# A change to a kernel

A Trainium2 kernel in Tile for eight cores. Each change is traced through the code before it is run; then its result is given, and at the end why.

## The reference

~~~python
import numpy as np
import jax
import jax.numpy as jnp
def _softmax(x, axis=-1):
    return jax.nn.softmax(x, axis=axis)
def _gelu(x):
    return jax.nn.gelu(x, approximate=True)
def _silu(x):
    return jax.nn.silu(x)
def _sigmoid(x):
    return jax.nn.sigmoid(x)
def _layernorm(x, axis=-1, eps=1e-05):
    m = jnp.mean(x, axis=axis, keepdims=True)
    v = jnp.var(x, axis=axis, keepdims=True)
    return (x - m) / jnp.sqrt(v + eps)
def _scatter_add(tgt, idx, src, axis=0):
    return tgt.at[idx].add(src)
def _segment_sum(src, seg, n):
    return jax.ops.segment_sum(src, seg, n)
kernel_name = 'mk_sandwich_d1_jaxref_r8_66b27e'
def setup_float32(seed: int=0):
    np.random.seed(seed)
    _w = jnp.asarray
    def _L0_attn_setup():
        import jax, jax.numpy as jnp
        import numpy as np
        H = 16
        HD = 64
        W = 128
        G = 32
        EPS = 1e-06
        NEG = -1e+30
        key = jax.random.key(0)
        ks = jax.random.split(key, 7)
        B, S, D = (1, 1024, 128)
        inner = H * HD
        s = 0.02
        return {'x': jax.random.normal(ks[0], (B, S, D), jnp.float32), 'norm_w': jnp.ones((D,), jnp.float32), 'w_q': jax.random.normal(ks[1], (D, inner), jnp.float32) * s, 'w_k': jax.random.normal(ks[2], (D, inner), jnp.float32) * s, 'w_v': jax.random.normal(ks[3], (D, inner), jnp.float32) * s, 'w_out': jax.random.normal(ks[4], (inner, D), jnp.float32) * s, 'scorer_w': jax.random.normal(ks[5], (D, 1), jnp.float32) * s, 'scorer_b': jnp.zeros((1,), jnp.float32)}
    _L0_attn_in = _L0_attn_setup()
    def _L0_ffn_setup():
        import jax, jax.numpy as jnp
        import numpy as np
        NUM_EXPERTS = 8
        CAPACITY = 80
        key = jax.random.key(0)
        ks = jax.random.split(key, 5)
        D, E, F = (128, NUM_EXPERTS, 512)
        inputs = jax.random.normal(ks[0], (2, 256, D), dtype=jnp.float32)
        gate_w = jax.random.normal(ks[1], (D, E), dtype=jnp.float32) * 0.02
        gate_b = jnp.zeros((E,), dtype=jnp.float32)
        w1 = jax.random.normal(ks[2], (E, D, F), dtype=jnp.float32) * 0.02
        b1 = jnp.zeros((E, F), dtype=jnp.float32)
        w2 = jax.random.normal(ks[3], (E, F, D), dtype=jnp.float32) * 0.02
        b2 = jnp.zeros((E, D), dtype=jnp.float32)
        return {'inputs': inputs, 'gate_w': gate_w, 'gate_b': gate_b, 'w1': w1, 'b1': b1, 'w2': w2, 'b2': b2}
    _L0_ffn_in = _L0_ffn_setup()
    _d = {'L0_attn_x': _L0_attn_in['x'], 'L0_attn_norm_w': _L0_attn_in['norm_w'], 'L0_attn_w_q': _L0_attn_in['w_q'], 'L0_attn_w_k': _L0_attn_in['w_k'], 'L0_attn_w_v': _L0_attn_in['w_v'], 'L0_attn_w_out': _L0_attn_in['w_out'], 'L0_attn_scorer_w': _L0_attn_in['scorer_w'], 'L0_attn_scorer_b': _L0_attn_in['scorer_b'], 'L0_ffn_gate_w': _L0_ffn_in['gate_w'], 'L0_ffn_gate_b': _L0_ffn_in['gate_b'], 'L0_ffn_w1': _L0_ffn_in['w1'], 'L0_ffn_b1': _L0_ffn_in['b1'], 'L0_ffn_w2': _L0_ffn_in['w2'], 'L0_ffn_b2': _L0_ffn_in['b2']}
    _x0 = _d['L0_attn_x']
    _d['L0_attn_x'] = jax.random.normal(jax.random.fold_in(jax.random.key(0), 1), (1, 2048, 128), dtype=_x0.dtype)
    del _x0
    return _d
def reference_float32(L0_attn_x, L0_attn_norm_w, L0_attn_w_q, L0_attn_w_k, L0_attn_w_v, L0_attn_w_out, L0_attn_scorer_w, L0_attn_scorer_b, L0_ffn_gate_w, L0_ffn_gate_b, L0_ffn_w1, L0_ffn_b1, L0_ffn_w2, L0_ffn_b2):
    def _L0_attn_ref(x, norm_w, w_q, w_k, w_v, w_out, scorer_w, scorer_b):
        import jax, jax.numpy as jnp
        import numpy as np
        H = 16
        HD = 64
        W = 128
        G = 32
        EPS = 1e-06
        NEG = -1e+30
        B, S, D = x.shape
        h = x * jax.lax.rsqrt(jnp.mean(x * x, axis=-1, keepdims=True) + EPS) * norm_w
        def proj(w):
            return jnp.einsum('bsd,de->bse', h, w).reshape(B, S, H, HD).transpose(0, 2, 1, 3)
        q, k, v = (proj(w_q), proj(w_k), proj(w_v))
        scale = HD ** (-0.5)
        nW = S // W
        qw = q.reshape(B, H, nW, W, HD)
        kw = k.reshape(B, H, nW, W, HD)
        vw = v.reshape(B, H, nW, W, HD)
        ll = jnp.einsum('bhnqd,bhnkd->bhnqk', qw, kw) * scale
        cm = jnp.tril(jnp.ones((W, W), bool))
        ll = jnp.where(cm, ll, NEG).reshape(B, H, S, W)
        scores = (jnp.einsum('bsd,do->bso', h, scorer_w) + scorer_b)[..., 0]
        _, idx = jax.lax.top_k(scores, G)
        kg = jnp.take_along_axis(k, idx[:, None, :, None], axis=2)
        vg = jnp.take_along_axis(v, idx[:, None, :, None], axis=2)
        lg = jnp.einsum('bhsd,bhgd->bhsg', q, kg) * scale
        pos = jnp.arange(S)
        gmask = idx[:, None, None, :] <= pos[None, None, :, None]
        lg = jnp.where(gmask, lg, NEG)
        attn = jax.nn.softmax(jnp.concatenate([ll, lg], axis=-1), axis=-1)
        a_loc = attn[..., :W].reshape(B, H, nW, W, W)
        o = jnp.einsum('bhnqk,bhnkd->bhnqd', a_loc, vw).reshape(B, H, S, HD)
        o = o + jnp.einsum('bhsg,bhgd->bhsd', attn[..., W:], vg)
        o = o.transpose(0, 2, 1, 3).reshape(B, S, H * HD)
        return x + jnp.einsum('bse,ed->bsd', o, w_out)
    def _L0_ffn_ref(inputs, gate_w, gate_b, w1, b1, w2, b2):
        import jax, jax.numpy as jnp
        import numpy as np
        NUM_EXPERTS = 8
        CAPACITY = 80
        D = inputs.shape[-1]
        tokens = inputs.reshape(-1, D)
        logits = tokens @ gate_w + gate_b
        probs = jax.nn.softmax(logits, axis=-1)
        expert_idx = jnp.argmax(probs, axis=-1)
        mask1 = jax.nn.one_hot(expert_idx, NUM_EXPERTS, dtype=jnp.float32)
        pos = jnp.sum(jnp.cumsum(mask1, axis=0) * mask1, axis=-1) - 1.0
        pos = pos.astype(jnp.int32)
        keep = (pos < CAPACITY).astype(jnp.float32)
        gate_prob = jnp.sum(probs * mask1, axis=-1)
        pos_oh = jax.nn.one_hot(pos, CAPACITY, dtype=jnp.float32)
        sec_mask = mask1[:, :, None] * pos_oh[:, None, :] * keep[:, None, None]
        combine_weights = sec_mask * gate_prob[:, None, None]
        dispatch = jnp.einsum('nec,nd->ecd', sec_mask, tokens)
        h = jax.nn.gelu(jnp.einsum('ecd,edf->ecf', dispatch, w1) + b1[:, None, :])
        expert_out = jnp.einsum('ecf,efd->ecd', h, w2) + b2[:, None, :]
        out = jnp.einsum('nec,ecd->nd', combine_weights, expert_out)
        return out.reshape(inputs.shape)
    x = L0_attn_x
    x = x + _layernorm(_L0_attn_ref(_layernorm(x, axis=-1), L0_attn_norm_w, L0_attn_w_q, L0_attn_w_k, L0_attn_w_v, L0_attn_w_out, L0_attn_scorer_w, L0_attn_scorer_b), axis=-1)
    x = x + _layernorm(_L0_ffn_ref(_layernorm(x, axis=-1), L0_ffn_gate_w, L0_ffn_gate_b, L0_ffn_w1, L0_ffn_b1, L0_ffn_w2, L0_ffn_b2), axis=-1)
    return x
_drawn_inputs = setup_float32
def setup_float32(seed=0):
    import zlib
    import numpy as np
    out = dict(_drawn_inputs(seed))
    spreads = {'L0_attn_norm_w': (1.0, 0.2),
     'L0_ffn_gate_b': (0.0, 0.1),
     'L0_ffn_b1': (0.0, 0.1),
     'L0_ffn_b2': (0.0, 0.1)}
    factors = {'L0_attn_w_q': 3.087, 'L0_attn_w_k': 3.775}
    for name, (base, spread) in spreads.items():
        noise = np.random.default_rng([zlib.crc32(name.encode()), seed]).standard_normal(out[name].shape)
        drawn = base * np.exp(spread * noise) if base else spread * noise
        out[name] = jnp.asarray(drawn.astype(out[name].dtype))
    for name, factor in factors.items():
        out[name] = (out[name] * factor).astype(out[name].dtype)
    return out
def setup_inputs():
    return {k: jnp.asarray(v).astype(jnp.bfloat16) for k, v in setup_float32(0).items()}
def reference(**inputs):
    out = reference_float32(**{k: v.astype(jnp.float32) for k, v in inputs.items()})
    return jax.tree.map(lambda v: v.astype(jnp.bfloat16), out)
~~~

## The kernel

This version passes the check below. Parts that the changes do not touch are left out, as marked.

~~~python
import concourse.bass as bass
from concourse import mybir
F32 = mybir.dt.float32
F16 = mybir.dt.float16
BF = mybir.dt.bfloat16
I32 = mybir.dt.int32
ALU = mybir.AluOpType
ACTF = mybir.ActivationFunctionType
AX = mybir.AxisListType
GROUPS = [list(range(8))]
NEG = -1.0e30
RL_LO = 1.0 / 6.0e4
RL_HI = 1.0 / 0.05
TINY = 1.1754943508222875e-38
def input_shard_spec():
    return {"L0_attn_x": (None, ("core_a", "core_b", "hbm"), None)}
def kernel(tc, ins, outs):
    nc = tc.nc
    v, s, g, pe, sp = nc.vector, nc.scalar, nc.gpsimd, nc.tensor, nc.sync
    x = ins["L0_attn_x"][0]
    out = outs[0]
    with tc.sbuf_pool(name="sb", bufs=1) as sb, \
         tc.psum_pool(name="pa", bufs=3) as pa, \
         tc.psum_pool(name="pb", bufs=2) as pb, \
         tc.manual_schedule(engines={mybir.EngineType.PE, mybir.EngineType.Activation, mybir.EngineType.DVE}):
        def T(shape, dt, name):
            return sb.tile(shape, dt, name=name)
        def PA(shape, dt=F32):
            return pa.tile(shape, dt, name="A", tag="A")
        def PB(shape, dt=F32):
            return pb.tile(shape, dt, name="B", tag="B")
        def mm(o_, l_, r_, start, stop=True):
            return pe.matmul(o_, lhsT=l_, rhs=r_, start=start, stop=stop, skip_group_check=True)
        xp = T([128, 2, 128], BF, "xp")
        sp.dma_start(out=xp[:], in_=x.rearrange("(p t) d -> p t d", t=2))
        nwc = T([128, 1], BF, "nwc")
        nwr = T([128, 128], BF, "nwr")
        swr = T([128, 128], BF, "swr")
        s.dma_start(out=nwr[:], in_=ins["L0_attn_norm_w"][:].unsqueeze(0).to_broadcast([128, 128]))
        sp.dma_start(out=swr[:], in_=ins["L0_attn_scorer_w"][:, :].rearrange("d o -> o d").to_broadcast([128, 128]))
        s.dma_start(out=nwc[:], in_=ins["L0_attn_norm_w"][:].unsqueeze(1))
        s.preload_act_table_set("natural_log_exp_and_others")
        gw = T([128, 8], BF, "gw")
        sp.dma_start(out=gw[:], in_=ins["L0_ffn_gate_w"][:, :])
        wk = T([128, 1024], BF, "wk")
        wq = T([128, 1024], BF, "wq")
# ... lines 47 to 50 left out
        gbr = T([128, 8], BF, "gbr")
        wob = T([128, 8, 128], BF, "wob")
        sp.dma_start(out=wob[:], in_=ins["L0_attn_w_out"][:, :].rearrange("(c p) d -> p c d", p=128))
        sp.dma_start(out=gbr[:], in_=ins["L0_ffn_gate_b"][:].unsqueeze(0).to_broadcast([128, 8]))
        b1 = T([128, 512], BF, "b1")
        b2 = T([80, 8, 128], BF, "b2")
        w1 = T([128, 8, 512], BF, "w1")
        w2 = T([128, 8, 4, 128], BF, "w2")
        eps5 = T([128, 1], F32, "eps5")
        g.memset(eps5[:], 1e-5)
        eps11 = T([128, 1], F32, "eps11")
        g.memset(eps11[:], 1e-11)
        warm_r = T([128, 512], F16, "warm_r")
        v.memset(warm_r[:], 0.0)
        one32 = T([128, 128], F32, "one32")
        v.memset(one32[:], 1.0)
        negt = T([128, 256], F32, "negt")
        v.memset(negt[:], -TINY)
        oneh = T([128, 128], F16, "oneh")
        v.memset(oneh[:], 1.0)
        oneb = T([128, 128], BF, "oneb")
        g.memset(oneb[:], 1.0)
        cand = T([16, 2, 66], F32, "cand")
        v.memset(cand[:], 0.0)
        kgbd = T([128, 8, 64], F16, "kgbd")
        v.memset(kgbd[:], 0.0)
        vg = T([128, 4, 65], F16, "vg")
        id32 = T([128, 128], F32, "id32")
        g.affine_select(out=id32[:], in_=one32[:], compare_op=ALU.is_equal, fill=0.0, base=0,
                        pattern=[[1, 128]], channel_multiplier=-1)
        idb = T([128, 128], BF, "idb")
        g.tensor_copy(out=idb[:], in_=id32[:])
        idh = T([128, 128], F16, "idh")
        g.tensor_copy(out=idh[:], in_=id32[:])
        tie = T([128, 2, 256], F32, "tie")
        for t in range(2):
            g.affine_select(out=tie[:, t], in_=negt[:], compare_op=ALU.is_gt, fill=0.0, base=t,
                            pattern=[[-1, 2], [-2, 128]], channel_multiplier=2)
        bias2 = T([128, 1], F32, "bias2")
        g.memset(bias2[:], 2.0)
        def iota32(shape, pattern, base, cm, name, dt=F32):
            t = T(shape, I32, name + "_i")
            g.iota(t[:], pattern=pattern, base=base, channel_multiplier=cm)
            f = T(shape, dt, name)
            g.tensor_copy(out=f[:], in_=t[:])
            return f
        z16 = T([128, 2, 129], F16, "z16")
        li_ = T([128, 2], I32, "li_")
        g.iota(li_[:], pattern=[[1, 2]], base=0, channel_multiplier=2)
        g.tensor_copy(out=z16[:, :, 128], in_=li_[:])
        slot4 = iota32([128, 4, 32], [[0, 4], [1, 32]], 0, 0, "slot4")
        pid_i = T([1, 1], I32, "pid_i")
        wp = PA([128, 512])
        for _ in range(8):
            mm(wp[:], warm_r[:, 0:128], warm_r[:], True)
        def rsqrt(dst, src, scale, bias, name):
            ln = T([128, 2], F32, name)
            s.activation(out=ln[:], in_=src, func=ACTF.Ln, scale=scale, bias=bias)
            s.activation(out=dst, in_=ln[:], func=ACTF.Exp, scale=-0.5)
            return ln
        def stats(src, name):
            st = T([128, 2, 6], F32, name + "_st")
            mv = T([128, 2, 2], F32, name + "_mv")
            for t in range(2):
                v.bn_stats(out=st[:, t], in_=src[:, t])
            for t in range(2):
                v.bn_aggr(out=mv[:, t], in_=st[:, t])
            return mv
        xTp = PA([128, 256], BF)
        for t in range(2):
            pe.transpose(xTp[:, t * 128:(t + 1) * 128], in_=xp[:, t], identity=idb[:])
        mvx = stats(xp, "xp")
        rz = T([128, 2], F32, "rz")
# ... lines 124 to 128 left out
        nmr = T([128, 2], F32, "nmr")
        jk = [T([128, 256], F32, "jk0"), T([128, 256], F32, "jk1")]
        dot = T([128, 2], F32, "dot")
        for t in range(2):
            v.scalar_tensor_tensor(out=jk[t][:, 0:128], in0=xp[:, t], scalar=mvx[:, t, 0:1], in1=ws[:], op0=ALU.subtract,
                                   op1=ALU.mult, accum_out=dot[:, t:t + 1])
            if t == 0:
                v.scalar_tensor_tensor(out=nmr[:], in0=mvx[:, :, 0], scalar=-1.0, in1=rz[:], op0=ALU.mult, op1=ALU.mult)
        sc = T([128, 2], F32, "sc")
        v.tensor_tensor(out=sc[:], in0=dot[:], in1=rz[:], op=ALU.mult)
        for t in range(2):
            s.activation(out=z16[:, t, 0:128], in_=xp[:, t], func=ACTF.Identity, scale=rz[:, t:t + 1], bias=nmr[:, t:t + 1])
        nw32 = T([128, 1], F32, "nw32")
        v.tensor_copy(out=nw32[:], in_=nwc[:])
        rp1 = PB([128, 256])
        for t in range(2):
            pe.transpose(rp1[:, t * 128:(t + 1) * 128], in_=sc[:, t:t + 1].to_broadcast([128, 128]), identity=id32[:])
        hTp = PB([128, 256], F16)
        for t in range(2):
            pe.transpose(hTp[:, t * 128:(t + 1) * 128], in_=z16[:, t, 0:128], identity=idh[:])
        hT = T([128, 256], F16, "hT")
        gw32 = T([128, 8], F32, "gw32")
        g.tensor_copy(out=gw32[:], in_=gw[:])
        s.activation(out=hT[:].rearrange("d (p t) -> d t p", t=2), in_=hTp[:].rearrange("d (t p) -> d t p", t=2),
                     func=ACTF.Copy, scale=nw32[:, 0:1])
        xT = T([128, 256], BF, "xT")
        s.copy(out=xT[:], in_=xTp[:])
        def ranks(rp, col, name):
            rk = T([128, 2], F32, name)
            for b in range(2):
                rk_i = v.scalar_tensor_tensor(out=jk[b][:].rearrange("p (t q) -> p t q", t=2), in0=rp, scalar=col(b),
                                              in1=tie[:, b].rearrange("p (t q) -> p t q", t=2), op0=ALU.subtract,
                                              op1=ALU.is_gt, accum_out=rk[:, b:b + 1])
            ranks.last = rk_i
            return rk
        pid = g.partition_id()
        g.store(pid_i[0:1, 0:1], pid)
        for _ in range(2):
            mm(wp[:], warm_r[:, 0:128], warm_r[:], True)
        rk1 = ranks(rp1[:].rearrange("p (t q) -> p t q", t=2), lambda b: sc[:, b:b + 1], "rk1")
        oh1 = T([128, 2, 32], F16, "oh1")
        v.tensor_tensor(out=oh1[:], in0=slot4[:, 0].unsqueeze(1).to_broadcast([128, 2, 32]), in1=rk1[:].unsqueeze(2).to_broadcast([128, 2, 32]), op=ALU.is_equal)
        oh1s = T([128, 2, 32], F32, "oh1s")
        v.tensor_tensor(out=oh1s[:], in0=slot4[:, 0].unsqueeze(1).to_broadcast([128, 2, 32]), in1=rk1[:].unsqueeze(2).to_broadcast([128, 2, 32]), op=ALU.is_equal)
        kT = T([128, 8, 256], F16, "kT")
        qT = T([128, 8, 256], F16, "qT")
        va = T([128, 2, 16, 65], F16, "va")
        g.memset(va[:, :, :, 64:65], 1.0)
        zero32 = T([128, 128], F32, "zero32")
        g.memset(zero32[:], 0.0)
        cmask = T([128, 128], BF, "cmask")
        g.affine_select(out=cmask[:], in_=zero32[:], compare_op=ALU.is_ge, fill=NEG,
                        base=0, pattern=[[1, 128]], channel_multiplier=-1)
        cm4 = cmask[:].unsqueeze(1).to_broadcast([128, 4, 128])
        PT = T([128, 2, 2, 2, 512], F16, "PT")
        def project(wt, dst, c4, *evac):
            p = PA([128, 4, 256])
            for c in range(4):
                cc_ = c4 * 4 + c
                mm(p[:, c], wt[:, cc_ * 128:(cc_ + 1) * 128], hT[:], c % 2 == 0)
            n_ = 4 // len(evac)
            es_ = [f(out=dst[:, c4 * 4 + n_ * i:c4 * 4 + n_ * i + n_], in_=p[:, n_ * i:n_ * i + n_]) for i, f in enumerate(evac)]
            if len(es_) == 2:
                tc.declare_no_dep(es_[1].ins, es_[0].ins, reason="separate banks")
        sps = {}
        def score_mm(hf, w):
            p = PA([128, 2, 512])
            sps[hf, w] = p
            for par in range(2):
                mm(p[:, par].rearrange("p (c q) -> p c q", c=4), idb[:], cm4, True, False)
            for c in range(4):
                cc_ = hf * 4 + c
                for par in range(2):
                    sl = slice(64 * par, 64 * par + 64)
                    mm(p[:, par, c * 128:(c + 1) * 128], kT[sl, cc_, w * 128:(w + 1) * 128],
                       qT[sl, cc_, w * 128:(w + 1) * 128], False)
        def score_exp(hf, w):
            s.activation(out=PT[:, w, hf], in_=sps[hf, w][:], func=ACTF.Exp, scale=0.125, bias=bias2[:, 0:1])
        vps = {}
        def value_mm(w):
            p = PA([128, 1024])
            vps[w] = p
            for c in range(2):
                mm(p[:, c * 512:(c + 1) * 512], hT[:, w * 128:(w + 1) * 128], wv[:, c * 512:(c + 1) * 512], True)
        def value_evac(w, c0, c1, evac):
            evac(out=va[:, w, c0:c1, 0:64], in_=vps[w][:].rearrange("p (h d) -> p h d", h=16)[:, c0:c1])
        project(wk, kT, 0, s.copy)
# ... lines 216 to 260 left out
        with tc.issue_after(trig):
# ... lines 262 to 302 left out
            for c in range(8):
                mm(kgp[:, c], wk[:, c * 128:(c + 1) * 128], hg[:], c == 0)
            vgp = PB([128, 4, 64])
            wv4 = wv[:].rearrange("p (a g b d) -> p a b g d", a=2, g=4, b=2)
            for j in range(4):
                mm(vgp[32 * j:32 * j + 32], hg[:], wv4[:, j // 2, j % 2], True)
            v.tensor_copy(out=kgbd[0:64, :, 0:32], in_=kgp[0:64])
            v.tensor_copy(out=kgbd[64:128, :, 32:64], in_=kgp[64:128])
            PG = T([128, 4, 256], F16, "PG")
            gm2 = gmask[:].unsqueeze(1).to_broadcast([128, 2, 256])
            pgp = PA([128, 4, 256])
            for hf in range(2):
                mm(pgp[:, 2 * hf:2 * hf + 2], idb[:], gm2, True, False)
            for gg in range(4):
                for k in range(2):
                    mm(pgp[64 * k:64 * k + 64, gg], kgbd[:, gg + 4 * k], qT[:, gg + 4 * k], False)
            for w in range(2):
                sl = slice(w * 128, w * 128 + 128)
                s.activation(out=PG[:, :, sl], in_=pgp[:, :, sl], func=ACTF.Exp, scale=0.125, bias=bias2[:, 0:1])
            v.tensor_copy(out=vg[:, :, 0:64], in_=vgp[:])
            value_evac(0, 8, 16, v.tensor_copy)
            value_mm(1)
            value_evac(1, 0, 16, s.copy)
            o16 = T([128, 2, 1024], F16, "o16")
            rl = T([128, 2, 4, 4], F32, "rl")
            oT = T([128, 8, 256], F16, "oT")
            pvt = {}
            pva = {}
            def pv_local(hf, w):
                if (hf, w) == (1, 0):
                    pvt[hf, w] = [PB([128, 260]), PB([128, 260])]
                else:
                    p = pva[hf, w] = PA([128, 2, 512])
                    pvt[hf, w] = [p[:, 0], p[:, 1]]
                for k in range(2):
                    for gg in range(4):
                        mm(pvt[hf, w][k][:, gg * 65:gg * 65 + 65], PT[:, w, hf, k, gg * 128:gg * 128 + 128], va[:, w, 8 * hf + 2 * gg + k], gg == 0, False)
            def pv_global(hf, w):
                for gg in range(4):
                    for k in range(2):
                        j = 2 * hf + k
                        sl = slice(32 * j, 32 * j + 32)
                        mm(pvt[hf, w][k][:, gg * 65:gg * 65 + 65], PG[sl, gg, w * 128:(w + 1) * 128], vg[sl, gg], False)
            def parts(hf, w):
                o_ = o16[:, w, hf * 512:(hf + 1) * 512].rearrange("p (g k d) -> p k g d", g=4, k=2)
                r_ = rl[:, w, hf * 2:hf * 2 + 2]
                if (hf, w) == (1, 0):
                    for k in range(2):
                        yield pvt[hf, w][k][:].rearrange("p (g d) -> p g d", g=4), r_[:, k], o_[:, k]
                else:
                    pv = pva[hf, w][:, :, 0:260].rearrange("p k (g d) -> p k g d", g=4)
                    yield pv, r_, o_
            def recip(hf, w):
                for pv, r_, o_ in parts(hf, w):
                    v.reciprocal(out=r_, in_=pv[..., 64])
            def normalise(hf, w):
                for pv, r_, o_ in parts(hf, w):
                    v.tensor_tensor(out=o_, in0=pv[..., 0:64], in1=r_.unsqueeze(len(r_.shape)).to_broadcast(list(o_.shape)), op=ALU.mult)
            def flip(hf, w, evac):
                if len(evac) == 2:
                    tp = PA([128, 2, 1024], F16)[:, :, 0:256].rearrange("p a (c q) -> p a c q", c=2)
                    for c in range(4):
                        cc_ = hf * 4 + c
                        pe.transpose(tp[:, c // 2, c % 2], in_=o16[:, w, cc_ * 128:(cc_ + 1) * 128], identity=idh[:])
                    es_ = [f(out=oT[:, hf * 4 + 2 * i:hf * 4 + 2 * i + 2, w * 128:(w + 1) * 128], in_=tp[:, i]) for i, f in enumerate(evac)]
                    tc.declare_no_dep(es_[1].ins, es_[0].ins, reason="separate banks")
                    return
                tp = (PA if (hf, w) == (0, 0) else PB)([128, 4, 128], F16)
                for c in range(4):
                    cc_ = hf * 4 + c
                    pe.transpose(tp[:, c], in_=o16[:, w, cc_ * 128:(cc_ + 1) * 128], identity=idh[:])
                evac[0](out=oT[:, hf * 4:hf * 4 + 4, w * 128:(w + 1) * 128], in_=tp[:])
            xc = T([128, 2, 128], F32, "xc")
            for t in range(2):
                g.tensor_scalar(out=xc[:, t], in0=xp[:, t], scalar1=mvx[:, t, 0:1], scalar2=None, op0=ALU.subtract)
            lnx = T([128, 2, 128], F32, "lnx")
            for t in range(2):
                g.tensor_scalar(out=lnx[:, t], in0=xc[:, t], scalar1=rx[:, t:t + 1], scalar2=None, op0=ALU.mult)
            vxe = T([128, 2], F32, "vxe")
            v.tensor_scalar(out=vxe[:], in0=mvx[:, :, 1], scalar1=1.0 + 1e-5, scalar2=None, op0=ALU.add)
            pv_local(0, 0)
            pv_local(1, 0)
            pv_global(0, 0)
            pv_global(1, 0)
            recip(0, 0)
            recip(1, 0)
            normalise(0, 0)
            normalise(1, 0)
            oT2 = oT[:].rearrange("p c (q t) -> p c t q", t=2)
            def project_out(hf):
                for t in range(2):
                    for c in range(4 * hf, 4 * hf + 4):
                        mm(a[:, t], oT2[:, c, t], wob[:, c], False, c == 7)
            pv_local(0, 1)
            pv_global(0, 1)
            recip(0, 1)
            normalise(0, 1)
            flip(0, 0, [s.copy])
            pv_local(1, 1)
            pv_global(1, 1)
            recip(1, 1)
            normalise(1, 1)
            flip(1, 0, [s.copy])
            a_ = PA([128, 2, 512])
            a = a_[:, :, 0:128]
            for t in range(2):
                mm(a[:, t], id32[:], lnx[:, t], True, False)
            flip(0, 1, [s.copy])
            okc = T([128, 2], F32, "okc")
            rlf = rl[:].rearrange("p w k g -> p (w k g)")
            v.scalar_tensor_tensor(out=jk[0][:, 0:32], in0=rlf, scalar=RL_LO, in1=rlf, op0=ALU.max, op1=ALU.is_equal,
                                   accum_out=okc[:, 0:1])
            v.scalar_tensor_tensor(out=jk[1][:, 0:32], in0=rlf, scalar=RL_HI, in1=rlf, op0=ALU.min, op1=ALU.is_equal,
                                   accum_out=okc[:, 1:2])
            flip(1, 1, [s.copy, v.tensor_copy])
            okp = PB([128, 1])
            for k in range(2):
                mm(okp[0:1], okc[:, k:k + 1], one32[:, 0:1], k == 0, k == 1)
            bad = T([1, 1], I32, "bad")
            v.tensor_scalar(out=bad[:], in0=okp[0:1], scalar1=-1.0, scalar2=float(2 * 128 * 32), op0=ALU.mult, op1=ALU.add)
            project_out(0)
            project_out(1)
            engs = (mybir.EngineType.PE, mybir.EngineType.Activation, mybir.EngineType.DVE)
            unsafe = nc.values_load(bad[0:1, 0:1], engines=engs, min_val=0, max_val=2 * 128 * 32,
                                    skip_runtime_bounds_check_because="a count of at most 2 * 128 * 32")
            fba = PA([128, 2, 512])
            fbb = PB([128, 256])
            fbt = PB([128, 4, 128], F16)
            nmx = T([128, 2], F32, "nmx")
            sm = T([128, 4], F32, "sm")
            sms = T([128, 2], F32, "sms")
            mq = T([128, 160], F32, "mq")
            sS = T([128, 2, 160], F32, "sS")
            kcat = T([128, 8, 160], F16, "kcat")
            p16 = T([128, 2, 128], F16, "p16")
            g16 = T([128, 128], F16, "g16")
            pT = T([128, 3, 128], F16, "pT")
            def shifted(w):
                ws_ = slice(w * 128, w * 128 + 128)
                v.memset(g16[:], 0.0)
                v.tensor_copy(out=kcat[:, :, 0:128], in_=kT[:, :, ws_])
                for k in range(2):
                    sl = slice(64 * k, 64 * k + 64)
                    v.tensor_copy(out=kcat[sl, :, 128:160], in_=kgbd[sl, :, 32 * k:32 * k + 32])
                mm(fbb[:, 0:128], cmask[:], idb[:], True)
                mm(fbb[:, 128:160], gmask[:, ws_], idb[:, 0:32], False)
                s.copy(out=mq[:], in_=fbb[:, 0:160])
                for c in range(8):
                    for k in range(2):
                        sl = slice(64 * k, 64 * k + 64)
                        mm(fba[:, k, 0:160], qT[sl, c, ws_], kcat[sl, c], True)
                    v.tensor_tensor(out=sS[:], in0=fba[:, :, 0:160], in1=mq[:].unsqueeze(1).to_broadcast([128, 2, 160]), op=ALU.add)
                    v.tensor_reduce(out=nmx[:], in_=sS[:], axis=AX.X, op=ALU.max)
                    v.tensor_scalar(out=nmx[:], in0=nmx[:], scalar1=-0.125, scalar2=None, op0=ALU.mult)
                    for k in range(2):
                        s.activation(out=p16[:, k], in_=sS[:, k, 0:128], func=ACTF.Exp, scale=0.125, bias=nmx[:, k:k + 1],
                                     accum_out=sm[:, k:k + 1])
                        g0 = 64 * (c // 4) + 32 * k
                        s.activation(out=g16[:, g0:g0 + 32], in_=sS[:, k, 128:160], func=ACTF.Exp, scale=0.125, bias=nmx[:, k:k + 1],
                                     accum_out=sm[:, 2 + k:3 + k])
                    v.tensor_tensor(out=sms[:], in0=sm[:, 0:2], in1=sm[:, 2:4], op=ALU.add)
                    v.reciprocal(out=sms[:], in_=sms[:])
                    for k in range(2):
                        pe.transpose(fbt[:, k], in_=p16[:, k], identity=idh[:])
                    pe.transpose(fbt[:, 2], in_=g16[:], identity=idh[:])
                    s.copy(out=pT[:], in_=fbt[:, 0:3])
                    for k in range(2):
                        j = 2 * (c // 4) + k
                        js = slice(32 * j, 32 * j + 32)
                        mm(fbb[:, 0:64], pT[:, k], va[:, w, 2 * c + k, 0:64], True, False)
                        mm(fbb[:, 0:64], pT[js, 2], vg[js, c % 4, 0:64], False)
                        v.tensor_scalar(out=o16[:, w, c * 128 + k * 64:c * 128 + k * 64 + 64], in0=fbb[:, 0:64],
                                        scalar1=sms[:, k:k + 1], scalar2=None, op0=ALU.mult)
            with tc.If(unsafe != 0, preferred_fallthrough_block=False):
                shifted(0)
            with tc.If(unsafe != 0, preferred_fallthrough_block=False):
                shifted(1)
                for w in range(2):
                    for hf in range(2):
                        for c in range(4):
                            cc_ = hf * 4 + c
                            pe.transpose(fbt[:, c], in_=o16[:, w, cc_ * 128:(cc_ + 1) * 128], identity=idh[:])
                        s.copy(out=oT[:, hf * 4:hf * 4 + 4, w * 128:(w + 1) * 128], in_=fbt[:])
                for t in range(2):
                    mm(a[:, t], id32[:], lnx[:, t], True, False)
                project_out(0)
                project_out(1)
            ew = T([128, 8], F32, "ew")
            for e in range(8):
                g.memset(ew[:, e:e + 1], 2.0 ** -e)
            triI = T([128, 128], F16, "triI")
            g.affine_select(out=triI[:], in_=oneh[:], compare_op=ALU.is_ge, fill=0.0,
                            base=0, pattern=[[1, 128]], channel_multiplier=-1)
            triS = T([128, 128], F16, "triS")
            g.affine_select(out=triS[:], in_=oneh[:], compare_op=ALU.is_gt, fill=0.0,
                            base=0, pattern=[[1, 128]], channel_multiplier=-1)
            eoff = T([128, 2, 8], F16, "eoff")
            eo_i = T([128, 2, 8], I32, "eo_i")
            g.iota(eo_i[:], pattern=[[0, 2], [256, 8]], base=-1, channel_multiplier=0)
            eo_f = T([128, 2, 8], F32, "eo_f")
            g.tensor_copy(out=eo_f[:], in_=eo_i[:])
            g.tensor_scalar(out=eoff[:], in0=eo_f[:], scalar1=1.0 / 128.0, scalar2=None, op0=ALU.mult)
            cslot = iota32([128, 8, 80], [[256, 8], [1, 80]], 0, 0, "cslot", F16)
            prow = iota32([128, 8], [[256, 8]], 0, 1, "prow")
            e256 = iota32([128, 8], [[256, 8]], 0, 0, "e256")
            rid = iota32([128, 8, 8], [[1, 8], [0, 8]], 0, 0, "rid")
            rlow = T([128, 8, 8], F32, "rlow")
            g.tensor_scalar(out=rlow[:], in0=rid[:], scalar1=own[:, 0:1], scalar2=None, op0=ALU.is_lt)
            g.memset(b1[:], 0.0)
            sp.dma_start(out=b2[:], in_=ins["L0_ffn_b2"][:, :].unsqueeze(0).to_broadcast([80, 8, 128]))
            sp.dma_start(out=b1[0:8], in_=ins["L0_ffn_b1"][:, :])
            after = mybir.DependencyInfo(mybir.DependencyClass.Sync, mybir.DependencyReason.DATA)
            for h in range(4):
                ld = sp.dma_start(out=w1[:, 2 * h:2 * h + 2], in_=ins["L0_ffn_w1"][2 * h:2 * h + 2].rearrange("e d f -> d e f"))
                tc.add_manual_dep(ld.ins, rank2_i.ins.name, after, reason="leave the queues to the exchange")
            for h in range(4):
                ld = sp.dma_start(out=w2[:, 2 * h:2 * h + 2], in_=ins["L0_ffn_w2"][2 * h:2 * h + 2].rearrange("e (p c) d -> p e c d", c=4))
                tc.add_manual_dep(ld.ins, rank2_i.ins.name, after, reason="leave the queues to the exchange")
# ... lines 521 to 529 left out
        mva = T([128, 2, 2], F32, "mva")
        c1_ = s.copy(out=as_[:, 1], in_=a[:, 1])
        b0_ = v.bn_stats(out=sta[:, 0], in_=a[:, 0])
        c0_ = s.copy(out=as_[:, 0], in_=a[:, 0])
        b1_ = v.bn_stats(out=sta[:, 1], in_=a[:, 1])
        tc.declare_no_dep(b0_.ins, c1_.ins, reason="separate banks")
        tc.declare_no_dep(b1_.ins, c0_.ins, reason="separate banks")
        for t in range(2):
            v.bn_aggr(out=mva[:, t], in_=sta[:, t])
        wp = PB([128, 512])
        for k in range(1):
            mm(wp[:], warm_r[:, 0:128], warm_r[:], True)
        aTp = PB([128, 256])
        for t in (1, 0):
            pe.transpose(aTp[:, t * 128:(t + 1) * 128], in_=as_[:, t], identity=id32[:])
        aT = T([128, 256], F32, "aT")
        s.copy(out=aT[:], in_=aTp[:])
        ra = T([128, 2], F32, "ra")
        lna = rsqrt(ra[:], mva[:, :, 1], 1.0, eps5[:, 0:1], "lna")
        ra2 = T([128, 2], F32, "ra2")
        s.activation(out=ra2[:], in_=lna[:], func=ACTF.Exp, scale=-1.0)
        gap = PB([128, 2, 8])
        for t in range(2):
            mm(gap[:, t], aT[:, t * 128:(t + 1) * 128], gw32[:], t == 0)
        c2 = T([128, 2], F32, "c2")
        for t in range(2):
            v.scalar_tensor_tensor(out=jk[t][:, 0:128], in0=a[:, t], scalar=2.0 / 128.0, in1=xc[:, t], op0=ALU.mult, op1=ALU.mult,
                                   accum_out=c2[:, t:t + 1])
        v1 = T([128, 2], F32, "v1")
        v2 = T([128, 2], F32, "v2")
        v.scalar_tensor_tensor(out=v2[:], in0=ra2[:], scalar=-1e-5, in1=vxe[:], op0=ALU.mult, op1=ALU.add)
        v.tensor_tensor(out=v1[:], in0=c2[:], in1=ra[:], op=ALU.mult)
        v.tensor_tensor(out=v1[:], in0=v1[:], in1=v2[:], op=ALU.add)
        r1 = T([128, 2], F32, "r1")
        rsqrt(r1[:], v1[:], 1.0, 0.0, "lnr")
# ... lines 565 to 569 left out
        for t in range(2):
            v.scalar_tensor_tensor(out=nL[:, t], in0=ng[:, t], scalar=ra[:, t:t + 1], in1=nX8[:, t], op0=ALU.mult, op1=ALU.add)
        u = T([128, 2, 128], F32, "u")
        nb = T([128, 2], F32, "nb")
        nbr = T([128, 2], F32, "nbr")
        nlg = T([128, 2, 8], F32, "nlg")
        def u_(t):
            v.scalar_tensor_tensor(out=u[:, t], in0=a[:, t], scalar=ra[:, t:t + 1], in1=xc[:, t], op0=ALU.mult, op1=ALU.add)
        v.scalar_tensor_tensor(out=nb[:], in0=mva[:, :, 0], scalar=-1.0, in1=ra[:], op0=ALU.mult, op1=ALU.mult)
        for t in range(2):
# ... lines 580 to 600 left out
        hps = [None] * 4
        def bias1(u_):
            hps[u_] = PA([128, 2, 512])
            for c in range(4):
                mm(hps[u_][:, c // 2, (c % 2) * 160:(c % 2) * 160 + 160], b1v[:, c], selx[:, u_ * 160:(u_ + 1) * 160], c % 2 == 0, False)
        def ffn1(u_):
            for c in range(4):
                for k in range(2):
                    e = 2 * u_ + k
                    o0 = (c % 2) * 160 + k * 80
                    mm(hps[u_][:, c // 2, o0:o0 + 80], w1v[:, e, c], xd[:, e * 80:(e + 1) * 80], False)
            s.activation(out=hh[:, u_].rearrange("p (a b) n -> p a (b n)", a=2), in_=hps[u_][:, :, 0:320], func=ACTF.Gelu_apprx_tanh)
        def ffn2(u_):
            y2 = (PB if u_ == 0 else PA)([128, 2, 128])
            for k in range(2):
                e = 2 * u_ + k
                for c in range(4):
                    mm(y2[0:80, k], hh[:, u_, c, k * 80:(k + 1) * 80], w2[:, e, c], k == 0 and c == 0, c == 3)
            e0 = 2 * u_
            v.tensor_tensor(out=yb[0:80, e0:e0 + 2], in0=y2[0:80], in1=b2[:, e0:e0 + 2], op=ALU.add)
# ... lines 621 to 640 left out
        for hf in range(2):
# ... lines 642 to 646 left out
        for hf in range(2):
# ... lines 648 to 691 left out
        yp = PB([128, 2, 128])
        def combine(es_):
            for e in es_:
                for t in range(2):
                    mm(yp[:, t], cb[0:80, e, t * 128:(t + 1) * 128], yb[0:80, e], t == 0 and e == 0, e == 7)
# ... lines 697 to 730 left out
~~~

## The check

Each version is built for the chip and then run in the instruction-level simulator with its race detector on. The run must end, and the outputs must be finite and agree with the reference within bounds. A version can fail by a data race, a semaphore race, a deadlock, NaN or inf, wrong values, a read of memory that it has not written, or a refusal by the build. The simulator fills memory that was never written with NaN and refuses most reads of bytes that still belong to an earlier tile. Tile gives a tile its slot at its first write; tiles of one tag take their slots in the order in which the code first writes them, while other ready work may be reordered; a deadlock over slots is found when the kernel is built.

## Change 1, to the kernel above

~~~diff
--- before.py
+++ after.py
@@ -10,7 +10,7 @@
 GROUPS = [list(range(8))]
 NEG = -1.0e30
 RL_LO = 1.0 / 6.0e4
-RL_HI = 1.0 / 0.05
+RL_HI = 1.0 / 4.0e-5
 TINY = 1.1754943508222875e-38
 def input_shard_spec():
     return {"L0_attn_x": (None, ("core_a", "core_b", "hbm"), None)}
@@ -87,7 +87,7 @@
             g.affine_select(out=tie[:, t], in_=negt[:], compare_op=ALU.is_gt, fill=0.0, base=t,
                             pattern=[[-1, 2], [-2, 128]], channel_multiplier=2)
         bias2 = T([128, 1], F32, "bias2")
-        g.memset(bias2[:], 2.0)
+        g.memset(bias2[:], -5.0)
         def iota32(shape, pattern, base, cm, name, dt=F32):
             t = T(shape, I32, name + "_i")
             g.iota(t[:], pattern=pattern, base=base, channel_multiplier=cm)
@@ -401,29 +401,28 @@
             pv_local(1, 1)
             pv_global(1, 1)
             recip(1, 1)
-            normalise(1, 1)
-            flip(1, 0, [s.copy])
-            a_ = PA([128, 2, 512])
-            a = a_[:, :, 0:128]
-            for t in range(2):
-                mm(a[:, t], id32[:], lnx[:, t], True, False)
-            flip(0, 1, [s.copy])
-            okc = T([128, 2], F32, "okc")
+            okc = T([128, 2], F16, "okc")
             rlf = rl[:].rearrange("p w k g -> p (w k g)")
             v.scalar_tensor_tensor(out=jk[0][:, 0:32], in0=rlf, scalar=RL_LO, in1=rlf, op0=ALU.max, op1=ALU.is_equal,
                                    accum_out=okc[:, 0:1])
             v.scalar_tensor_tensor(out=jk[1][:, 0:32], in0=rlf, scalar=RL_HI, in1=rlf, op0=ALU.min, op1=ALU.is_equal,
                                    accum_out=okc[:, 1:2])
+            normalise(1, 1)
+            flip(1, 0, [s.copy])
+            a_ = PA([128, 2, 512])
+            a = a_[:, :, 0:128]
+            for t in range(2):
+                mm(a[:, t], id32[:], lnx[:, t], True, False)
+            okp = a_[0:1, 0, 256:257]
+            for k in range(2):
+                mm(okp, okc[:, k:k + 1], oneh[:, 0:1], False, k == 1)
+            mm(a_[0:1, 1, 256:257], wob[:, 0, 0:1], wob[:, 0, 0:1], False)
+            flip(0, 1, [s.copy])
+            bad = T([1, 1], I32, "bad")
+            v.tensor_scalar(out=bad[:], in0=okp, scalar1=-1.0, scalar2=float(2 * 128 * 32), op0=ALU.mult, op1=ALU.add)
             flip(1, 1, [s.copy, v.tensor_copy])
-            okp = PB([128, 1])
-            for k in range(2):
-                mm(okp[0:1], okc[:, k:k + 1], one32[:, 0:1], k == 0, k == 1)
-            bad = T([1, 1], I32, "bad")
-            v.tensor_scalar(out=bad[:], in0=okp[0:1], scalar1=-1.0, scalar2=float(2 * 128 * 32), op0=ALU.mult, op1=ALU.add)
-            project_out(0)
-            project_out(1)
             engs = (mybir.EngineType.PE, mybir.EngineType.Activation, mybir.EngineType.DVE)
-            unsafe = nc.values_load(bad[0:1, 0:1], engines=engs, min_val=0, max_val=2 * 128 * 32,
+            unsafe = nc.values_load(bad[0:1, 0:1], min_val=0, max_val=2 * 128 * 32,
                                     skip_runtime_bounds_check_because="a count of at most 2 * 128 * 32")
             fba = PA([128, 2, 512])
             fbb = PB([128, 256])
@@ -433,56 +432,64 @@
             sms = T([128, 2], F32, "sms")
             mq = T([128, 160], F32, "mq")
             sS = T([128, 2, 160], F32, "sS")
-            kcat = T([128, 8, 160], F16, "kcat")
+            kf = T([128, 160], F16, "kf")
+            qf = T([128, 128], F16, "qf")
+            vf = T([128, 2, 64], F16, "vf")
+            vgf = T([128, 64], F16, "vgf")
             p16 = T([128, 2, 128], F16, "p16")
             g16 = T([128, 128], F16, "g16")
             pT = T([128, 3, 128], F16, "pT")
-            def shifted(w):
+            def shifted(w, hf, c4):
                 ws_ = slice(w * 128, w * 128 + 128)
-                v.memset(g16[:], 0.0)
-                v.tensor_copy(out=kcat[:, :, 0:128], in_=kT[:, :, ws_])
+                cd = bass.ds(c4 + 4 * hf, 1)
                 for k in range(2):
                     sl = slice(64 * k, 64 * k + 64)
-                    v.tensor_copy(out=kcat[sl, :, 128:160], in_=kgbd[sl, :, 32 * k:32 * k + 32])
-                mm(fbb[:, 0:128], cmask[:], idb[:], True)
-                mm(fbb[:, 128:160], gmask[:, ws_], idb[:, 0:32], False)
-                s.copy(out=mq[:], in_=fbb[:, 0:160])
-                for c in range(8):
-                    for k in range(2):
-                        sl = slice(64 * k, 64 * k + 64)
-                        mm(fba[:, k, 0:160], qT[sl, c, ws_], kcat[sl, c], True)
-                    v.tensor_tensor(out=sS[:], in0=fba[:, :, 0:160], in1=mq[:].unsqueeze(1).to_broadcast([128, 2, 160]), op=ALU.add)
-                    v.tensor_reduce(out=nmx[:], in_=sS[:], axis=AX.X, op=ALU.max)
-                    v.tensor_scalar(out=nmx[:], in0=nmx[:], scalar1=-0.125, scalar2=None, op0=ALU.mult)
-                    for k in range(2):
-                        s.activation(out=p16[:, k], in_=sS[:, k, 0:128], func=ACTF.Exp, scale=0.125, bias=nmx[:, k:k + 1],
-                                     accum_out=sm[:, k:k + 1])
-                        g0 = 64 * (c // 4) + 32 * k
-                        s.activation(out=g16[:, g0:g0 + 32], in_=sS[:, k, 128:160], func=ACTF.Exp, scale=0.125, bias=nmx[:, k:k + 1],
-                                     accum_out=sm[:, 2 + k:3 + k])
-                    v.tensor_tensor(out=sms[:], in0=sm[:, 0:2], in1=sm[:, 2:4], op=ALU.add)
-                    v.reciprocal(out=sms[:], in_=sms[:])
-                    for k in range(2):
-                        pe.transpose(fbt[:, k], in_=p16[:, k], identity=idh[:])
-                    pe.transpose(fbt[:, 2], in_=g16[:], identity=idh[:])
-                    s.copy(out=pT[:], in_=fbt[:, 0:3])
-                    for k in range(2):
-                        j = 2 * (c // 4) + k
-                        js = slice(32 * j, 32 * j + 32)
-                        mm(fbb[:, 0:64], pT[:, k], va[:, w, 2 * c + k, 0:64], True, False)
-                        mm(fbb[:, 0:64], pT[js, 2], vg[js, c % 4, 0:64], False)
-                        v.tensor_scalar(out=o16[:, w, c * 128 + k * 64:c * 128 + k * 64 + 64], in0=fbb[:, 0:64],
-                                        scalar1=sms[:, k:k + 1], scalar2=None, op0=ALU.mult)
+                    v.tensor_copy(out=kf[sl, 128:160], in_=kgbd[sl, cd, 32 * k:32 * k + 32].rearrange("p a q -> p (a q)"))
+                v.tensor_copy(out=kf[:, 0:128], in_=kT[:, cd, ws_].rearrange("p a q -> p (a q)"))
+                s.copy(out=qf[:], in_=qT[:, cd, ws_].rearrange("p a q -> p (a q)"))
+                s.copy(out=vf[:], in_=va[:, w, bass.ds(c4 * 2 + 8 * hf, 2), 0:64])
+                s.copy(out=vgf[:], in_=vg[:, bass.ds(c4, 1), 0:64].rearrange("p a d -> p (a d)"))
+                for k in range(2):
+                    sl = slice(64 * k, 64 * k + 64)
+                    mm(fba[:, k, 0:160], qf[sl], kf[sl], True)
+                v.tensor_tensor(out=sS[:], in0=fba[:, :, 0:160], in1=mq[:].unsqueeze(1).to_broadcast([128, 2, 160]), op=ALU.add)
+                v.tensor_reduce(out=nmx[:], in_=sS[:], axis=AX.X, op=ALU.max)
+                v.tensor_scalar(out=nmx[:], in0=nmx[:], scalar1=-0.125, scalar2=None, op0=ALU.mult)
+                for k in range(2):
+                    s.activation(out=p16[:, k], in_=sS[:, k, 0:128], func=ACTF.Exp, scale=0.125, bias=nmx[:, k:k + 1],
+                                 accum_out=sm[:, k:k + 1])
+                    g0 = 64 * hf + 32 * k
+                    s.activation(out=g16[:, g0:g0 + 32], in_=sS[:, k, 128:160], func=ACTF.Exp, scale=0.125, bias=nmx[:, k:k + 1],
+                                 accum_out=sm[:, 2 + k:3 + k])
+                v.tensor_tensor(out=sms[:], in0=sm[:, 0:2], in1=sm[:, 2:4], op=ALU.add)
+                v.reciprocal(out=sms[:], in_=sms[:])
+                for k in range(2):
+                    pe.transpose(fbt[:, k], in_=p16[:, k], identity=idh[:])
+                pe.transpose(fbt[:, 2], in_=g16[:], identity=idh[:])
+                s.copy(out=pT[:], in_=fbt[:, 0:3])
+                for k in range(2):
+                    j = 2 * hf + k
+                    js = slice(32 * j, 32 * j + 32)
+                    mm(fbb[:, 0:64], pT[:, k], vf[:, k], True, False)
+                    mm(fbb[:, 0:64], pT[js, 2], vgf[js], False)
+                    v.tensor_scalar(out=o16[:, w, bass.ds(c4 * 128 + (512 * hf + 64 * k), 64)], in0=fbb[:, 0:64],
+                                    scalar1=sms[:, k:k + 1], scalar2=None, op0=ALU.mult)
+            project_out(0)
+            project_out(1)
             with tc.If(unsafe != 0, preferred_fallthrough_block=False):
-                shifted(0)
-            with tc.If(unsafe != 0, preferred_fallthrough_block=False):
-                shifted(1)
+                v.memset(g16[:], 0.0)
                 for w in range(2):
+                    ws_ = slice(w * 128, w * 128 + 128)
+                    mm(fbb[:, 0:128], cmask[:], idb[:], True)
+                    mm(fbb[:, 128:160], gmask[:, ws_], idb[:, 0:32], False)
+                    s.copy(out=mq[:], in_=fbb[:, 0:160])
                     for hf in range(2):
+                        with tc.For_i(0, 4, 1, hint_engines=engs) as c4:
+                            shifted(w, hf, c4)
                         for c in range(4):
                             cc_ = hf * 4 + c
                             pe.transpose(fbt[:, c], in_=o16[:, w, cc_ * 128:(cc_ + 1) * 128], identity=idh[:])
-                        s.copy(out=oT[:, hf * 4:hf * 4 + 4, w * 128:(w + 1) * 128], in_=fbt[:])
+                        s.copy(out=oT[:, hf * 4:hf * 4 + 4, ws_], in_=fbt[:])
                 for t in range(2):
                     mm(a[:, t], id32[:], lnx[:, t], True, False)
                 project_out(0)
~~~

### Trace

1. Hunks in order.
 - `RL_HI` goes from 20 to 25000.
 - `bias2` goes from 2.0 to -5.0; it is the Exp bias for `PT` and `PG`.
 - `okc` becomes F16 and its two reductions move ahead of `normalise(1, 1)`.
 - `okp` leaves pool tag B and becomes column 256 of bank 0 of `a_` (tag A). A one-column product goes to column 256 of bank 1.
 - `bad` moves ahead of `flip(1, 1)`.
 - `values_load` loses `engines=engs`.
 - `kcat` is replaced by `kf`, `qf`, `vf`, `vgf`, and `shifted` becomes one step of a dynamic loop.
 - `project_out` moves after the load, and the two Ifs become one that contains four `For_i` loops.

2. Does the new bias break the range test? Both numerator and sum carry e^(-5) instead of e^2, a factor e^-7 = 1/1097, which the division removes. The old floor 0.05 / 1097 = 4.56e-5; the new floor is 4e-5, nearly the same score limit. The ceiling 6e4 stays, so no F16 element can exceed 65504 in an accepted row.

3. Does F16 lose the weights? q has spread about 0.02·3.087·√128 = 0.70 and k about 0.85. A 64-long dot gives about 4.8, times 0.125 about 0.6. Typical weights are near e^-5 = 0.0067, and F16 becomes subnormal at 6.1e-5, i.e. at a score near -4.7, many spreads away. Row 0 of a window may hold one local key; its weight is still a normal F16 number. Masked entries give exp(-1.25e29) = 0 as before. The `va` column of ones sums the same rounded weights.

4. Is the moved `okc` computed from a complete `rl`? The writers are `recip(0, 0)`, `recip(1, 0)`, `recip(0, 1)`, `recip(1, 1)`. Each fills `rl[:, w, hf * 2:hf * 2 + 2]`, so all 32 values per partition are written, and the last call is the line just before. The reads come after it on DVE, with Tile making the waits. `jk[0]` and `jk[1]` are scratch.

5. Is F16 exact for `okc`? Each entry counts at most 32, and F16 is exact to 2048. The PE then adds in fp32 up to 8192, also exact. Whether the builder objects to a two-byte `accum_out` is not settled by the printed lines; the Trainium skill names only int32 as a rejected accumulator-read dtype. This remains a risk without a line showing it.

6. Bits of `okp`. `mm(a[:, t], id32[:], lnx[:, t], True, False)` runs for t = 0 and 1. The Trainium skill (PSUM page) says the first-matmul flag clears the whole 2 KiB bank on every quadrant written, here all four. Bank 0 column 256 is therefore clear in quadrant 0. For k = 0, `mm(okp, okc[:, k:k + 1], oneh[:, 0:1], False, ...)` overwrites and sets the bit; k = 1 adds. `okp` is the full sum, with no stale data. Columns 0..127 keep their bits, so `project_out` still adds onto `lnx`. `oneh` is 1.0 in all 128 rows.

7. The product into `a_[0:1, 1, 256:257]`: bank 1 was cleared by t = 1, so it overwrites. `wob` is bf16 [128, 8, 128], loaded by an early DMA that Tile waits on. The slices are [128, 1], giving one output. No printed line reads it. It touches no column of `a`.

8. Can DVE's read of `okp` meet a PE write to bank 0? Before it, PE's writes to bank 0 end with the k = 1 product, which the read depends on. After it, PE's next writes to `a_` are in `project_out`. Between them stands `values_load(bad[0:1, 0:1], ...)` on PE as well, and `bad` is what that DVE instruction writes; Tile's same-bank tracking orders the pair too. PE's work in between, `flip(0, 1)` and `flip(1, 1)`, is in other tiles, and live tiles share no bank.

9. Slots. Tag A first writes run: pva(0,0), pva(0,1), flip(0,0), pva(1,1), `a_`, flip(1,1), `fba`. `a_` can take a slot once pva(0,1) or flip(0,0) is drained: `normalise(0, 1)` precedes on DVE, `s.copy` on ScalarE. flip(1,1) needs another of those slots, or that of pva(1,1), released by `normalise(1, 1)`, which is issued before it and waits on no later PE work. `fba` similarly. Tag B: flip(1,0), flip(0,1), then `fbb` and `fbt`, after two ScalarE copies. Removing the old `okp` takes one link out of that chain.

10. Does the new order make a cycle? DVE: `okc`, `normalise(1, 1)`, `bad`, evacuation of flip(1,1). PE: flip(1,0), `a_`, `okp`, flip(0,1), flip(1,1), load, `project_out`. `bad` needs `okp`, which needs `okc`, issued earlier on DVE. flip(1,1) needs `normalise(1, 1)`, also earlier. ScalarE copies need only PE transposes earlier in that order. Every edge points forward.

11. Loop arithmetic. hf = 0, c4 = 0: `cd` is 0, `va` heads 0..1, `vg` group 0, `o16` from 0 and 64. hf = 0, c4 = 2: c = 2, heads 4..5, `o16` from 256 and 320. hf = 1, c4 = 3: c = 7, heads 14..15, `vg` 3, `o16` from 896 and 960, ending at 1024. The old indices 2·c + k, c % 4 and c·128 + k·64 agree. `g0` = 64·hf + 32·k and j = 2·hf + k agree.

12. Are the new tiles filled before use? `kf[:, 0:128]` comes from `kT`, `kf[sl, 128:160]` from both halves of `kgbd`, so PE's [64, 160] operand is full. `qf`, `vf` and `vgf` are full copies. `g16` is zeroed once; later trips leave older columns, but the product reads only `pT[js, 2]`, rows written in that trip. `mq` is copied out of `fbb` before the loop overwrites columns 0:64. Matmul operands are static; only DVE and ScalarE take dynamic offsets. The partition starts here are legal: 0, 32, 64, 96 for the 32-row `js` slices, 0 and 64 for the 64-row `sl` slices.

13. Engines. The loop's back edge is an all-engine barrier, so every engine has to take the branch; dropping `engines=engs` makes the value available to all five. `bad` is in SBUF, readable by them. SP and Pool now wait for `bad`, which depends on nothing printed that is issued later. The left-out collective lines precede this, for the collective before `with tc.issue_after(trig):`.

14. If the branch is taken, `a` is restarted by `True` products and `project_out` repeated; if not, `a` already holds the result. The later `declare_no_dep` pairs still read separate banks, and `okp` was consumed long before.

15. Weighing. No certain fault was found. The riskiest new access is `okp` inside `a_`, closed by the `True` products into `a[:, t]` ahead of it and by the PE load of `bad` before `project_out`. What remains open is builder acceptance of the F16 accumulator and of a loop nested in an If. The forecast is a pass.

Verdict before the run: it passes the check (chance of passing: 77 in 100).

### Result

The version passed the check.

## Why change 1 passed

A near version produced NaN or inf:

~~~text
concourse.bass_interp.WorkerFailure: Worker process crashed during simulation: 1 (exit code 1), 2 (exit code 1), 3 (exit code 1), 4 (exit code 1), 5 (exit code 1), 6 (exit code 1), 7 (exit code 1), 8 (exit code 1)
Worker 1 raised bass_rust.NonfiniteError: the PE array's copy of I-440's weights has 8256 nonfinite elements, 50.390625%
(The other workers' errors are in this exception's `raised`, and on stderr.)
~~~

From that version to this one (the hunks that bear on the fault; 3 others are left out):

~~~diff
--- before.py
+++ after.py
@@ -11,5 +11,5 @@
 NEG = -1.0e30
 RL_LO = 1.0 / 6.0e4
-RL_HI = 1.0 / 0.05
+RL_HI = 1.0 / 4.0e-5
 TINY = 1.1754943508222875e-38
 def input_shard_spec():
@@ -88,5 +88,5 @@
                             pattern=[[-1, 2], [-2, 128]], channel_multiplier=2)
         bias2 = T([128, 1], F32, "bias2")
-        g.memset(bias2[:], 14.0)
+        g.memset(bias2[:], -5.0)
         def iota32(shape, pattern, base, cm, name, dt=F32):
             t = T(shape, I32, name + "_i")
~~~

The easiest place to break is the F16 store of `score_exp`: `PT` is F16, and its Exp adds `bias2` before rounding. F16 ends at 65504, and ln 65504 is about 11.09. That rule is F16 arithmetic; the refusal comes from the message.

The near version had `g.memset(bias2[:], 14.0)`. A score of 0 then gives e^14, about 1.2 million, so every unmasked score above about -2.9 becomes inf. Masked entries stay 0. The message fits: 8256 is 128·129/2, the causal triangle with its diagonal, and 8256/16384 is 50.390625%. I-440's weights are therefore likely one [128, 128] slice of `PT` in `pv_local`; a `PG` slice has only 32·128 = 4096 elements.

The range test could not help, because `bad` is computed only after those products.

`g.memset(bias2[:], -5.0)` moves overflow to a score near 16.1. `RL_HI = 1.0 / 4.0e-5` goes with it: a row with one key of score 0 sums to about 0.0067, whose reciprocal, about 148, passes 25000 but would have failed the old 20 and sent the run to the fallback (not run).

The moved count is safe because the `True` products into `a[:, t]` clear both banks' bits first, by the skill page's zero-region rule, and Tile, which orders two engines' accesses to one bank of a tile, keeps `project_out`'s writes to bank 0 behind DVE's read of `okp`.

On a chip. No chip run of this version is shown, and a pass in the simulator leaves that open.

The trace in hindsight. The forecast was right. Steps 2 and 3 decided it: the floor, which e^7 (about 1097) would put at 4.56e-5 and the code puts at 4e-5 (a factor of 1250), and the F16 range; both recount correctly.

Step 8 is false in "PE's work in between, `flip(0, 1)` and `flip(1, 1)`, is in other tiles": `mm(a_[0:1, 1, 256:257], ...)` also stands there and writes `a_`, in bank 1, while `okp` is in bank 0. The same line makes step 8's "PE's next writes to `a_` are in `project_out`" false; that holds only for bank 0.

Steps 8 and 13 guess which engines `values_load` serves without `engines=`. Step 13's "The left-out collective lines precede this" rests on lines not printed.

The result settles step 5's doubt about an F16 `accum_out` and step 15's about a loop inside an If: the build accepts both. It does not show that the fallback branch ran.

To carry over. When a change moves a constant Exp bias whose output is F16, compute the largest and smallest stored weight at typical scores, and rescale a floor on the row sums by the same factor, while a ceiling that guards F16's 65504 stays; a fallback tested after the products cannot keep an inf out of them.
